# Input loading, block-number packing and the final normalisation pipeline of the GNN kernel, split into earlier-starting pieces

A Trainium2 kernel in raw Bass, reviewed for correctness before it was run.

## The reference

~~~python
import numpy as np
import jax
import jax.numpy as jnp
def _softmax(x, axis=-1):
    return jax.nn.softmax(x, axis=axis)
def _gelu(x):
    return jax.nn.gelu(x, approximate=True)
def _silu(x):
    return jax.nn.silu(x)
def _sigmoid(x):
    return jax.nn.sigmoid(x)
def _layernorm(x, axis=-1, eps=1e-05):
    m = jnp.mean(x, axis=axis, keepdims=True)
    v = jnp.var(x, axis=axis, keepdims=True)
    return (x - m) / jnp.sqrt(v + eps)
def _scatter_add(tgt, idx, src, axis=0):
    return tgt.at[idx].add(src)
def _segment_sum(src, seg, n):
    return jax.ops.segment_sum(src, seg, n)
kernel_name = 'mk_gnn_resnorm_d1_gnn_r8_02b777'
def setup_inputs(seed: int=0):
    np.random.seed(seed)
    _w = jnp.asarray
    def _rec_inputs():
        import jax
        import jax.numpy as jnp
        _gk = jax.random.key(seed)
        x = -0.000202 + 1 * jax.random.normal(jax.random.fold_in(_gk, 1), (12500, 128), jnp.float32)
        src = jax.random.randint(jax.random.fold_in(_gk, 2), (400000,), 0, 12500, jnp.int32)
        dst = jnp.minimum((12500 * jax.random.uniform(jax.random.fold_in(_gk, 3), (400000,)) ** 2.0).astype(jnp.int32), 99999)
        _o = jnp.argsort(dst, stable=True)
        src = src[_o]
        dst = dst[_o]
        return (x, src, dst)
    x, src, dst = _rec_inputs()
    def _L0_gnn_setup():
        import jax, jax.numpy as jnp
        import numpy as np
        N_NODES = 6250
        N_EDGES = 100000
        D_MODEL = 128
        N_HEAD = 8
        key = jax.random.key(seed)
        k1, k2, k3, k4, k5 = jax.random.split(key, 5)
        scale = 1.0 / np.sqrt(D_MODEL)
        return {'embeds': jax.random.normal(k1, (N_NODES, D_MODEL), dtype=jnp.float32), 'edge_index': jax.random.randint(k2, (2, N_EDGES), 0, N_NODES, dtype=jnp.int64), 'qTrans': jax.random.normal(k3, (D_MODEL, D_MODEL), dtype=jnp.float32) * scale, 'kTrans': jax.random.normal(k4, (D_MODEL, D_MODEL), dtype=jnp.float32) * scale, 'vTrans': jax.random.normal(k5, (D_MODEL, D_MODEL), dtype=jnp.float32) * scale, 'ln_scale': jnp.ones((D_MODEL,), dtype=jnp.float32), 'ln_bias': jnp.zeros((D_MODEL,), dtype=jnp.float32)}
    _L0_gnn_all = _L0_gnn_setup()
    _L0_gnn_in = {k: v for k, v in _L0_gnn_all.items() if k in ('qTrans', 'kTrans', 'vTrans', 'ln_scale', 'ln_bias')}
    del _L0_gnn_all
    return {'x': x, 'src': src, 'dst': dst, 'L0_gnn_qTrans': _L0_gnn_in['qTrans'], 'L0_gnn_kTrans': _L0_gnn_in['kTrans'], 'L0_gnn_vTrans': _L0_gnn_in['vTrans'], 'L0_gnn_ln_scale': _L0_gnn_in['ln_scale'], 'L0_gnn_ln_bias': _L0_gnn_in['ln_bias']}
def reference(x, src, dst, L0_gnn_qTrans, L0_gnn_kTrans, L0_gnn_vTrans, L0_gnn_ln_scale, L0_gnn_ln_bias):
    import jax
    import jax.numpy as jnp
    def _L0_gnn_ref(embeds, edge_index, qTrans, kTrans, vTrans, ln_scale, ln_bias):
        import jax, jax.numpy as jnp
        import numpy as np
        N_NODES = 6250
        N_EDGES = 100000
        D_MODEL = 128
        N_HEAD = 8
        rows = edge_index[0]
        cols = edge_index[1]
        n, d = embeds.shape
        e = rows.shape[0]
        h = N_HEAD
        hd = d // h
        rowEmbeds = embeds[rows]
        colEmbeds = embeds[cols]
        q = (rowEmbeds @ qTrans).reshape(e, h, hd)
        k = (colEmbeds @ kTrans).reshape(e, h, hd)
        v = (colEmbeds @ vTrans).reshape(e, h, hd)
        att = jnp.einsum('ehd,ehd->eh', q, k)
        att = jnp.clip(att, -10.0, 10.0)
        expAtt = jnp.exp(att)
        attNorm = jax.ops.segment_sum(expAtt, rows, num_segments=n)[rows]
        att = expAtt / (attNorm + 1e-08)
        resEdges = (att[:, :, None] * v).reshape(e, d)
        res = jax.ops.segment_sum(resEdges, rows, num_segments=n)
        res = res + embeds
        mu = jnp.mean(res, axis=-1, keepdims=True)
        var = jnp.var(res, axis=-1, keepdims=True)
        out = (res - mu) * jax.lax.rsqrt(var + 1e-06) * ln_scale + ln_bias
        return out
    edge_index = jnp.stack([src, dst])
    x = _layernorm(x + _L0_gnn_ref(x, edge_index, L0_gnn_qTrans, L0_gnn_kTrans, L0_gnn_vTrans, L0_gnn_ln_scale, L0_gnn_ln_bias), axis=-1)
    return x
_drawn_inputs = setup_inputs
def setup_inputs(seed=0):
    import zlib
    import numpy as np
    out = dict(_drawn_inputs(seed))
    spreads = {'L0_gnn_ln_scale': (1.0, 0.2), 'L0_gnn_ln_bias': (0.0, 0.1)}
    factors = {}
    for name, (base, spread) in spreads.items():
        noise = np.random.default_rng([zlib.crc32(name.encode()), seed]).standard_normal(out[name].shape)
        drawn = base * np.exp(spread * noise) if base else spread * noise
        out[name] = jnp.asarray(drawn.astype(out[name].dtype))
    for name, factor in factors.items():
        out[name] = (out[name] * factor).astype(out[name].dtype)
    return out
~~~

## The kernel before

This version passed the check below.

Parts that the change does not touch are left out, as marked.

~~~python
import concourse.bass as bass
from concourse import mybir
from contextlib import ExitStack
P = 128
NODES, EDGES, D, H = 12500, 400000, 128, 8
HD = D // H
NB = -(-NODES // P)
TAIL = NODES - (NB - 1) * P
SIDE = 4096
LOG_P, LOG_ALL = 7, 19
EP = EDGES // P
EGROUPS = -(-EP // P)
GROUPS = EGROUPS + 1
CHG, CHUNKS = 4, 7
assert EP * P == EDGES and NB * (P - 1) <= P * P
assert CHG * (CHUNKS - 1) < EGROUPS and GROUPS <= CHG * CHUNKS and GROUPS * P <= SIDE and GROUPS * P * P <= 1 << LOG_ALL
LOC_SHIFT, BLK_SHIFT = 14, 22
KEY_BASE = 1 << 29
SENT_BIT = 1 << LOC_SHIFT
FILLER = KEY_BASE - (1 << BLK_SHIFT) + SENT_BIT
G = 4
FULL = (EDGES + NB * (P - 1)) // P
TILES = -(-FULL // G) * G
QUADS = TILES // G
ITERS = -(-QUADS // 4)
WD = D + H
KV = 2 * D
CH = 512
XC = 7
NCH = NB // XC
assert NCH * XC == NB
def flat(t, part_elems, off, dims, rows=P):
    dims = [d for d in dims if d[1] > 1] or [[1, 1]]
    return bass.AP(t, off, [[part_elems, rows]] + dims)
def bcast(v):
    return bass.AP(v.tensor, v.offset, [[0, P], [1, D]])
def build(nc, x, src, dst, wq, wk, wv, ln_scale, ln_bias, out):
    f32, bf16, i32 = mybir.dt.float32, mybir.dt.bfloat16, mybir.dt.int32
    ALU, ACT, AX = mybir.AluOpType, mybir.ActivationFunctionType, mybir.AxisListType
    ET = mybir.EngineType
    ctx = ExitStack()
    with ctx:
        def sb(name, shape, dt):
            return ctx.enter_context(nc.sbuf_tensor(name, shape, dt))
        def sem(name):
            return ctx.enter_context(nc.semaphore(name))
        kv_dram = nc.dram_tensor("kv_rows", [NB * P, KV], f32, kind="Internal").ap()
# ... lines 48 to 70 left out
        src_in = acc[:, 0:EP].bitcast(i32)
        dst_in = acc[:, SIDE:SIDE + EGROUPS * P].bitcast(i32)
        junk = acc[:, 2 * SIDE:2 * SIDE + (EP + 1) // 2].bitcast(bf16)
        assert 2 * SIDE + (EP + 1) // 2 <= NB * WD
        xs = kv[:, :, :, :].rearrange("p a b c -> p (a b c)")[:, 0:2 * XC * D].rearrange("p (s b d) -> p s b d", s=2, b=XC)
        kv_out_buf = wgt[:, :, :, :].rearrange("p a b c -> p (a b c)")[:, 0:2 * KV].rearrange("p (s c) -> p s c", s=2)
# ... lines 77 to 79 left out
        kv_flat = kv[:, :, :, :].rearrange("p a b c -> p (a b c)")
        blk_parts = [blk_pack[:, :]] + [v[0:1, 0:QUADS] for v in (
            keys[:, SIDE - QUADS:SIDE].bitcast(i32),
            onehot32[:, :, :].rearrange("p a b -> p (a b)").bitcast(i32),
            wgt[:, :, :, :].rearrange("p a b c -> p (a b c)").bitcast(i32))]
        assert QUADS <= 2 * G * P and TILES + QUADS <= SIDE
        small = kv_flat[:, 2 * XC * D:4 * G * KV]
        tri, cols_f, below, at_u, low_v, diff = (small[:, n * P:(n + 1) * P] for n in range(6))
        few_f, few_i = small[:, 6 * P:6 * P + 8], small[:, 6 * P + 8:6 * P + 16].bitcast(i32)
        psum = ctx.enter_context(nc.psum_tensor("psum", [P, 8 * CH], f32))
        def bank(n):
            return psum[:, n * CH:(n + 1) * CH]
        consts = sem("consts")
        const_v = sem("const_v")
        src_in_s, dst_in_s = sem("src_loaded"), sem("dst_loaded")
        w_in, tail_in = sem("w_loaded"), sem("x_tail_loaded")
        x_in = [sem("x_loaded_0"), sem("x_loaded_1")]
        settled_p, settled_v = sem("settled_pool"), sem("settled_dve")
        chain_v = sem("dve_step")
        chain_p = sem("pool_step")
        counted = sem("counted")
        sent_v, sent_pe = sem("sentinels_by_dve"), sem("sentinels_by_pe")
        xt_psum, xt_sb, proj, qkv_sb, q_stored = (sem(n) for n in ("xt_psum", "xt_sb", "projected", "kv_in_sbuf", "q_in_sbuf"))
        kv_out = [sem("kv_stored_0"), sem("kv_stored_1")]
        c_sorted, c_flipped, c_moved = sem("chunk_sorted"), sem("chunk_flipped"), sem("chunk_moved")
        decoded = sem("decoded")
        acc_zero = sem("acc_zero")
        ring_ready, oh_ready, t_ready, ohT_ready, oh32_ready = (sem(n) for n in ("ring_ready", "onehot_ready", "transposed", "onehotT_ready", "onehot32_ready"))
        q_ready, seg_ready, exp_ready = sem("q_gathered"), sem("seg_summed"), sem("exp_ready")
        att_done, w_done, acc_done = sem("att_clipped"), sem("weighted"), sem("accumulated")
        gathered = [sem(f"kv_gathered_{n}") for n in range(4)]
        xf_in = [sem(f"x_again_{n}") for n in range(4)]
        sc_in = sem("scale_loaded")
        stored = [sem(f"out_stored_{n}") for n in range(4)]
        chain_1, chain_2 = sem("first_norm_step"), sem("second_norm_step")
        var1, std1, coef1, norm1, res2, var2, std2, coef2, norm2 = (sem(n) for n in (
            "var1", "std1", "coef1", "norm1", "res2", "var2", "std2", "coef2", "norm2"))
        block = ctx.enter_context(nc.Block())
        def side(buf):
            return buf * SIDE
        PROJECT_AT = range(16, 23)
        ALL_DOWN = "down"
        FIRST_COUNTS = 28
        COUNTS_AFTER = {1: 6, 3: 6, 4: 2, 5: 6, 6: 3, 7: 6, 8: 4, 9: 6, 10: 5, 11: 6, 12: 6, 13: 6, 14: 7}
        SENT_FLIP = 15
        SENT_PHASE = 17
        assert 1 << (SENT_PHASE - 1 - 2 * LOG_P) <= EGROUPS and (EGROUPS - 1) % (1 << (SENT_PHASE - 1 - 2 * LOG_P)) == 0
        def plan():
            steps = [("T", k, j) for k in range(1, LOG_P + 1) for j in range(k - 1, -1, -1)]
            for k in range(LOG_P + 1, LOG_ALL + 1):
                n = 2 * (k - LOG_P - 1)
                steps.append(("flip", n, k))
                steps += [("R", k, j) for j in range(k - 1, LOG_P - 1, -1)]
                if k < LOG_ALL:
                    steps.append(("flip", n + 1, k))
                    steps += [("T", k, j) for j in range(LOG_P - 1, -1, -1)]
            return steps
        PLAN = plan()
        def groups_in(k):
            return GROUPS if k >= SENT_PHASE else EGROUPS
        def negated_group(k, g):
            return 2 * LOG_P <= k < LOG_ALL and bool(g >> (k - 2 * LOG_P) & 1)
        def flip_chunks(n):
            k = LOG_P + 1 + n // 2
            total = groups_in(k if n % 2 else k - 1)
            order = {LOG_ALL: [0, 4, 1, 5, 2, 6, 3], LOG_ALL - 1: [0, 2, 1, 3, 4, 6, 5]}.get(k, range(CHUNKS)) if n % 2 == 0 else range(CHUNKS)
            return [(c * CHG, min(CHG, total - c * CHG)) for c in order]
        def buffers():
            at, found = 0, []
# ... lines 149 to 152 left out
        BUF = buffers()
        FLIPS = [(s, PLAN[s][1], PLAN[s][2]) for s in range(len(PLAN)) if PLAN[s][0] == "flip"]
        NTR = len(FLIPS)
        END = BUF[-1]
        IDX = 1 - END
        tiles_i = keys[:, side(END):side(END) + TILES].bitcast(i32)
        idx_i = keys[:, side(IDX):side(IDX) + TILES].bitcast(i32)
        def quad_columns(q):
            both = keys[:, :].bitcast(i32).rearrange("p (two c) -> p two c", two=2)
            return both[:, :, bass.ds(q * G, G)]
        FIRST_IS_IDX = IDX == 0
        R_IDX, R_LOC = (0, 1) if FIRST_IS_IDX else (1, 0)
        def seg(j, t):
            return bank(4 + 2 * (j % 2) + t // 2)[:, (t % 2) * WD:(t % 2 + 1) * WD]
        CLAMPED = "each packed block is the minimum of itself and NB - 1, taken on the chip"
        def has(q):
            return not isinstance(q, int) or q < QUADS
        def packed_blocks(engine, first_quad, n):
            return nc.values_load_multi_w_load_instructions(blk_pack[0:1, bass.ds(first_quad, n)], engines=(engine,),
                                                            min_val=0, max_val=(1 << G * LOG_P) - 1,
                                                            skip_runtime_bounds_check_because=CLAMPED)[1]
        def places(packed, width):
            fields = [(packed >> (LOG_P * t)) & (P - 1) if t < G - 1 else packed >> (LOG_P * t) for t in range(G)]
            return [nc.snap(nc.s_assert_within(f, 0, NB - 1, skip_runtime_bounds_check_because=CLAMPED) * width)
                    for f in fields]
        STEPS_1, STEPS_2 = 7, 3
        FIN = NCH
        SLOT = SIDE // 2
        def res(u):
            return keys[:, u * SLOT:u * SLOT + XC * D].rearrange("p (b d) -> p b d", b=XC)
        def res_b(u):
            return keys[:, u * SLOT + XC * D:u * SLOT + 2 * XC * D].rearrange("p (b d) -> p b d", b=XC)
        STAT = 21
        assert 2 * XC * D + XC * STAT <= SLOT
        def stat(u):
            return keys[:, u * SLOT + 2 * XC * D:u * SLOT + 2 * XC * D + XC * STAT].rearrange("p (b s) -> p b s", b=XC)
        xs4 = kv_flat[:, 0:4 * XC * D].rearrange("p (s b d) -> p s b d", s=4, b=XC)
        scale_bc = prod[:, 0:D]
        bias_bc = prod[:, D:2 * D]
        @block.sync
        def _(sp):
            for t, into, done in ((src, src_in, src_in_s), (dst, dst_in[:, 0:EP], dst_in_s)):
                sp.dma_start(into, t.rearrange("(p c) -> p c", p=P)).then_inc(done, 16)
            for n, w in enumerate((wq, wk, wv)):
                sp.dma_start(w_all[:, n * D:(n + 1) * D], w).then_inc(w_in, 16)
            sp.wait_ge(consts, 1)
            sp.dma_start(x_tail[0:TAIL, :], x[(NB - 1) * P:NODES, :]).then_inc(tail_in, 16)
            def load_x(c, nblocks, into, slot, done):
                rows = x[bass.ds(c * XC * P, nblocks * P), :]
                sp.dma_start(into[:, slot, 0:nblocks, :], rows.rearrange("(b p) d -> p b d", p=P)).then_inc(done, 16)
            load_x(0, XC, xs, 0, x_in[0])
            load_x(1, XC, xs, 1, x_in[1])
            def prep(i, last, before_last):
                for u in range(2 * XC):
                    b = i * (2 * XC) + u
                    sp.wait_ge(qkv_sb, b + 1)
                    sp.dma_start(kv_dram[bass.ds(b * P, P), :], kv_out_buf[:, u % 2, :]).then_inc(kv_out[u % 2], 16)
                    if u % XC == XC - 1 and not last:
                        c = 2 * i + (2 if u < XC else 3)
                        sp.wait_ge(xt_psum, b + 1)
                        n = XC - 1 if before_last and u >= XC else XC
                        load_x(c, n, xs, u // XC, x_in[u // XC])
            with sp.Fori(0, NCH // 2 - 2) as i:
                prep(i, False, False)
            prep(NCH // 2 - 2, False, True)
            prep(NCH // 2 - 1, True, False)
            sp.wait_ge(w_done, QUADS)
            sp.dma_start(scale_bc, bcast(ln_scale)).then_inc(sc_in, 16)
            sp.dma_start(bias_bc, bcast(ln_bias)).then_inc(sc_in, 16)
            def load_again(c, u, full, old):
                if old:
                    sp.wait_ge(res2, c - 3)
                rows = XC if full else XC - 1
                load_x(c, rows, xs4, u, xf_in[u])
                if not full:
                    sp.dma_start(xs4[0:TAIL, u, XC - 1, :], x[(NB - 1) * P:NODES, :]).then_inc(xf_in[u], 16)
            def store(c, u, full):
                sp.wait_ge(norm2, c + 1)
                rows = XC if full else XC - 1
                to = out[bass.ds(c * XC * P, rows * P), :]
                sp.dma_start(to.rearrange("(b p) d -> p b d", p=P), res(u)[:, 0:rows, :]).then_inc(stored[u], 16)
                if not full:
                    sp.dma_start(out[(NB - 1) * P:NODES, :], res(u)[0:TAIL, XC - 1, :]).then_inc(stored[u], 16)
            for c in range(4):
                load_again(c, c, True, False)
            with sp.Fori(0, FIN // 4 - 1) as i:
                for u in range(4):
                    store(i * 4 + u, u, True)
# ... lines 241 to 245 left out
            for u in range(4):
                sp.wait_ge(stored[u], 16 * len(range(u, FIN, 4)) + (16 if (FIN - 1) % 4 == u else 0))
        @block.gpsimd
        def _(pool):
# ... lines 250 to 281 left out
            for s in range(2):
                pool.wait_ge(kv_out[s], 16 * (NB // 2))
            def gather(i, first):
                for j in range(4):
                    q = i * 4 + j
# ... lines 287 to 303 left out
            def final(i, slots):
                for u in range(slots):
                    c = 4 * i + u
                    n = c * 2 + base
                    pool.wait_ge(chain_1, c * STEPS_1 + 4)
                    pool.tensor_tensor(xs4[:, u, :, :], xs4[:, u, :, :], bc(bias_bc), ALU.add).then_inc(chain_p, 1)
                    pool.wait_ge(norm1, c + 1)
                    pool.tensor_tensor(res_b(u), res_b(u), bc(scale_bc), ALU.mult).then_inc(chain_p, 1)
                    pool.wait_ge(chain_p, n + 2)
                    pool.tensor_tensor(res_b(u), res_b(u), xs4[:, u, :, :], ALU.add).then_inc(res2, 1)
# ... lines 314 to 317 left out
        def _(act):
# ... lines 319 to 324 left out
            with act.Fori(0, 2) as i:
                for u in range(FIRST_COUNTS // 2):
                    count(i * (FIRST_COUNTS // 2) + (u + 1))
            def pair(g, u, first):
                b0 = g * (2 * XC) + 2 * u
                for h in range(2):
# ... lines 331 to 367 left out
            assert t == NB
            act.wait_ge(decoded, 1)
            def copy_ring(q, j, gathers):
                if gathers is not None:
# ... lines 372 to 390 left out
            for q in range(4):
                copy_ring(q, q, None)
            act.wait_ge(decoded, 2)
            for q in range(3):
                move_T(q, q, q < 2)
            exps(0, 0, True)
            def steps(i, first):
                for j in range(4):
                    s = i * 4 + j
# ... lines 400 to 411 left out
            steps(ITERS - 1, False)
            def root(u, o, var, std, c):
                act.wait_ge(var, c + 1)
                act.activation(stat(u)[:, :, o + 2], stat(u)[:, :, o + 1], ACT.Sqrt).then_inc(std, 1)
            def normalise(u, o, coef, norm, c, a, b):
                act.wait_ge(coef, c + 1)
                for k in range(XC):
                    ins = act.activation(b[:, k, :], a[:, k, :], ACT.Identity, scale=stat(u)[:, k, o + 3:o + 4],
                                         bias=stat(u)[:, k, o + 4:o + 5])
                ins.then_inc(norm, 1)
            def final(i, slots, old, new):
                for u in range(slots):
                    c, v = 4 * i + u, (u + 2) % 4
# ... lines 425 to 441 left out
        def _(pe):
            pe.wait_ge(consts, 2)
            def pair(g, u, first, last):
                b0 = g * (2 * XC) + 2 * u
                x14 = kv_flat[:, 0:2 * XC * D]
# ... lines 447 to 451 left out
                for h in range(2):
                    pe.wait_ge(xt_sb, b0 + h + 1)
                    if not first:
                        pe.wait_ge(qkv_sb, b0 + h - 1)
                    pe.matmul(bank(2 + h)[:, 0:3 * D], xT[:, h, :], w_all[:, :], start=True, stop=True).then_inc(proj, 1)
            def project(g):
                pe.wait_ge(x_in[0], 16 * g + 16)
# ... lines 459 to 462 left out
            def sentinels():
                own = bank(CHUNKS)
                pe.wait_ge(sent_v, 1)
                pe.matmul(own[0:NB, 0:1], diff[:, 0:NB], ones[:, 0:1], start=True, stop=True).then_inc(sent_pe, 1)
                pe.wait_ge(sent_v, 2)
                pe.matmul(own[0:NB, 0:1], tri[0:NB, 0:NB], few_f[0:NB, 0:1], start=True, stop=True).then_inc(sent_pe, 1)
                pe.wait_ge(sent_v, 3)
                pe.matmul(own[:, P:2 * P], ones[0:NB, :], below[0:NB, :], start=True, stop=False)
                pe.matmul(own[:, P:2 * P], low_v[0:NB, :], at_u[0:NB, :], start=False, stop=True).then_inc(sent_pe, 1)
            for s, n, k in FLIPS:
                at = side(BUF[s])
# ... lines 474 to 490 left out
            def transposes(q, j, first2):
                pe.wait_ge(oh_ready, q + 1)
                if not first2:
                    pe.wait_ge(ohT_ready, q - 1)
                for t in range(G):
# ... lines 496 to 498 left out
            def gather_q(q, j, packed, first2):
                at = places(packed, D)
                pe.wait_ge(ohT_ready, q + 1)
                if not first2:
                    pe.wait_ge(att_done, q - 1)
                for t in range(G):
                    ins = pe.matmul(bank(2 + j % 2)[:, t * D:(t + 1) * D], onehotT[:, j % 2, t * P:(t + 1) * P],
                                    q_nodes[:, bass.ds(at[t], D)], start=True, stop=True)
                ins.then_inc(q_ready, 1)
            def segment_sum(q, j, first2):
                pe.wait_ge(w_done, q + 1)
                pe.wait_ge(oh32_ready, q + 1)
                if not first2:
                    pe.wait_ge(acc_done, (q - 1) * G)
                for t in range(G):
                    ins = pe.matmul(seg(j, t), onehot32[:, j % 2, t * P:(t + 1) * P], wgt[:, j % 2, t, :], start=True, stop=True)
                ins.then_inc(seg_ready, 1)
            for q in range(3):
                transposes(q, q, q < 2)
            pe.wait_ge(decoded, 3)
            early = packed_blocks(ET.PE, 0, 2)
            for q in range(2):
                gather_q(q, q, early[q], True)
            def steps(i, first):
                n = sum(has(i * 4 + 2 + j) for j in range(4))
                if n:
                    later = packed_blocks(ET.PE, i * 4 + 2, n)
                for j in range(4):
                    s = i * 4 + j
                    if has(s + 2):
                        gather_q(s + 2, j + 2, later[j], False)
                    if has(s + 3):
                        transposes(s + 3, j + 3, False)
                    if has(s - 1) and not (first and j == 0):
                        segment_sum(s - 1, j + 3, first and j <= 2)
            steps(0, True)
            with pe.Fori(1, ITERS - 2) as i:
                steps(i, False)
            steps(ITERS - 2, False)
            steps(ITERS - 1, False)
            if QUADS % 4 == 0:
                segment_sum(QUADS - 1, 3, False)
        @block.vector
        def _(dve):
            steps_v = [0]
            def link(ins):
                steps_v[0] += 1
                ins.then_inc(chain_v, 1)
                dve.wait_ge(chain_v, steps_v[0])
            dve.memset(dst_in[:, EP:EGROUPS * P], FILLER)
            dve.wait_ge(chain_p, 1)
            for m in range(LOG_P):
                link(dve.tensor_scalar(sign_i[:, m:m + 1], part_no[:, :], m, 1, ALU.logical_shift_right, ALU.bitwise_and))
            dve.tensor_scalar(sign[:, :], sign_i[:, :], -2.0, 1.0, ALU.mult, ALU.add).then_inc(const_v, 1)
            dve.wait_ge(const_v, 1)
            link(dve.tensor_scalar(key_const[:, 0:1], part_no[:, :], 31, KEY_BASE, ALU.logical_shift_left, ALU.bitwise_or))
            link(dve.tensor_scalar(key_const[:, 1:2], part_no[:, :], 31, None, ALU.logical_shift_left))
            first, other = (keys[:, side(b):side(b) + EGROUPS * P].bitcast(i32) for b in (BUF[0], 1 - BUF[0]))
            dve.tensor_scalar(first[:, EP:], dst_in[:, EP:], key_const[:, 1:2], None, ALU.bitwise_or)
            dve.wait_ge(src_in_s, 16)
            link(dve.tensor_scalar(other[:, 0:EP], src_in, LOC_SHIFT + 1, key_const[:, 0:1], ALU.logical_shift_left, ALU.bitwise_or))
            dve.wait_ge(dst_in_s, 16)
            link(dve.tensor_tensor(first[:, 0:EP], other[:, 0:EP], dst_in[:, 0:EP], ALU.bitwise_or))
            def compare(to, at, o, dist, dims, down, negated=False):
                first_op, second_op = (ALU.max, ALU.min) if down else (ALU.min, ALU.max)
                a, b = (flat(keys, 2 * SIDE, at + o + h, dims) for h in (0, dist))
                low, high = (flat(keys, 2 * SIDE, to + o + h, dims) for h in (0, dist))
                if negated:
                    dve.scalar_tensor_tensor(low, b, -1.0, a, ALU.mult, first_op)
                    return dve.scalar_tensor_tensor(high, b, -1.0, a, ALU.mult, second_op)
                dve.tensor_tensor(low, a, b, first_op)
                return dve.tensor_tensor(high, a, b, second_op)
            def exchange(to, at, k, j, g0, ng, negated=False):
                o, n, d = g0 * P, ng * P, 1 << j
                if k is not None and k != ALL_DOWN:
                    hi, rest = [2 << k, n >> (k + 1)], [[2 * d, 1 << (k - 1 - j)], [1, d]]
                    if negated or (k - 1 - j > 0 and j > 0 and hi[1] > 1):
                        for start, down in ((0, False), (1 << k, True)):
                            ins = compare(to, at, o + start, d, [hi] + rest, down, negated)
                        return ins
                    dims = [hi, [1 << k, 2]] + rest
                    a, b = (flat(keys, 2 * SIDE, at + o + h, dims) for h in (0, d))
                    dve.tensor_tensor(flat(keys, 2 * SIDE, to + o, [hi, [(1 << k) + d, 2]] + rest), a, b, ALU.min)
                    return dve.tensor_tensor(flat(keys, 2 * SIDE, to + o + d, [hi, [(1 << k) - d, 2]] + rest), a, b, ALU.max)
                down = k == ALL_DOWN
                whole, rest = divmod(n, 2 * d)
# ... lines 585 to 588 left out
                if both:
                    ins = compare(to, at, o, d, [[1, both]], down)
                if min(rest, d) > both:
                    ins = dve.tensor_copy(keys[:, to + o + both:to + o + min(rest, d)], keys[:, at + o + both:at + o + min(rest, d)])
                return ins
            def sentinels(part):
                own = bank(CHUNKS)
                if part == 0:
                    dve.wait_ge(consts, 2)
                    dve.wait_ge(counted, NB - 1)
                    dve.tensor_tensor(diff[:, 0:NB], cnt[:, 0:NB], cnt[:, 1:NB + 1], ALU.subtract).then_inc(sent_v, 1)
                    return
                dve.wait_ge(sent_pe, part)
                i, f = few_i[0:NB, :], few_f[0:NB, :]
                if part == 1:
                    link(dve.tensor_scalar(i[:, 0:1], own[0:NB, 0:1], 0.5, None, ALU.mult))
                    link(dve.tensor_scalar(i[:, 0:1], i[:, 0:1], P - 1, None, ALU.bitwise_and))
                    link(dve.tensor_scalar(i[:, 0:1], i[:, 0:1], -1.0, float(P), ALU.mult, ALU.add))
# ... lines 607 to 658 left out
            by_quad = tiles_i[0:1, :].rearrange("p (q g) -> p g q", g=G)
            def decode(lo, hi, n):
                for t in range(G):
                    dve.tensor_scalar(blk_parts[t][:, lo:hi], by_quad[:, t, lo:hi], BLK_SHIFT, P - 1, ALU.logical_shift_right, ALU.bitwise_and)
                cols = slice(lo * G, hi * G)
                link(dve.tensor_scalar(idx_i[:, cols], tiles_i[:, cols], (1 << LOC_SHIFT) - 1, None, ALU.bitwise_and))
                dve.tensor_scalar(tiles_i[:, cols], tiles_i[:, cols], LOC_SHIFT, 2 * P - 1, ALU.logical_shift_right,
                                  ALU.bitwise_and).then_inc(decoded, 1)
                dve.wait_ge(decoded, n)
            for n in range(2):
                dve.wait_ge(kv_out[n], 16 * (NB // 2))
            decode(0, 4, 1)
            decode(4, QUADS, 2)
            def onehots(q, j, first):
                dve.wait_ge(ring_ready, q + 1)
                if not first:
                    dve.wait_ge(t_ready, q - 3)
                    dve.wait_ge(oh32_ready, q - 3)
# ... lines 677 to 680 left out
            def products(q, j, arrived):
# ... lines 682 to 684 left out
                ps = bank(2 + j % 2).rearrange("p (g d) -> p g d", g=G)
                dve.tensor_tensor(p, kv[:, j % 4, :, 0:D], ps, ALU.mult).then_inc(chain_v, 1)
            def reduce_heads(q, j):
                dve.wait_ge(chain_v, base_v + 2 * q + 1)
                dve.tensor_reduce(att[:, j % 2, :], prod[:, :].rearrange("p (gh e) -> p gh e", e=HD), AX.X, ALU.add
                                  ).then_inc(chain_v, 1)
            def clip(q, j):
                dve.wait_ge(chain_v, base_v + 2 * q + 2)
                dve.tensor_scalar(att[:, j % 2, :], att[:, j % 2, :], -10.0, 10.0, ALU.max, ALU.min).then_inc(att_done, 1)
            def weight(q, j):
                dve.wait_ge(exp_ready, q + 1)
                w = wgt[:, j % 2, :, 0:D].rearrange("p g (h e) -> p g h e", h=H)
                v = kv[:, j % 4, :, D:KV].rearrange("p g (h e) -> p g h e", h=H)
                e = wgt[:, j % 2, :, D:WD].unsqueeze(3).to_broadcast([P, G, H, HD])
                dve.tensor_tensor(w, v, e, ALU.mult).then_inc(w_done, 1)
            def accumulate(q, j, t, at, first):
                if t == 0:
                    dve.wait_ge(seg_ready, q + 1)
                if not (first and t == 0):
                    dve.wait_ge(acc_done, q * G + t)
                a = acc[:, bass.ds(at[t], WD)]
                dve.tensor_tensor(a, a, seg(j, t), ALU.add).then_inc(acc_done, 1)
            for q in range(3):
                onehots(q, q, True)
            for t in range(G):
                part = blk_parts[t]
                link(dve.tensor_scalar(part, part, float(NB - 1), float(1 << LOG_P * t), ALU.min, ALU.mult))
                if t:
                    ins = dve.tensor_tensor(blk_parts[0], blk_parts[0], part, ALU.bitwise_or)
                    if t < G - 1:
                        link(ins)
            ins.then_inc(decoded, 1)
            dve.wait_ge(decoded, 3)
            base_v = steps_v[0]
            dve.wait_ge(acc_zero, 1)
            products(0, 0, 16 * G)
            reduce_heads(0, 0)
            clip(0, 0)
            def steps(i, first):
                for j in range(4):
                    s = i * 4 + j
                    old = has(s - 2) and not (first and j < 2)
                    new = has(s + 1)
                    if has(s - 1) and not (first and j == 0):
                        weight(s - 1, j + 3)
                    if has(s + 3):
                        onehots(s + 3, j + 3, first and j == 0)
                    if j == 0:
                        start = 0 if first else i * 4 - 2
                        packed = packed_blocks(ET.DVE, start, 2 if first else sum(has(start + n) for n in range(4)))
                    if old:
                        at = places(packed[j - 2 if first else j], WD)
                    if new:
                        products(s + 1, j + 1, (i + (j + 1) // 4) * (16 * G) + 16 * G)
                    def add(t):
                        if old:
                            accumulate(s - 2, j + 2, t, at, first and j == 2)
                    add(0)
                    if new:
                        reduce_heads(s + 1, j + 1)
                    add(1)
                    if new:
                        clip(s + 1, j + 1)
                    add(2)
                    add(3)
            steps(0, True)
            with dve.Fori(1, ITERS - 2) as i:
                steps(i, False)
            steps(ITERS - 2, False)
            steps(ITERS - 1, False)
            left = [q for q in (QUADS - 2, QUADS - 1) if q >= 4 * ITERS - 2]
            if QUADS % 4 == 0:
                weight(QUADS - 1, 3)
            if left:
                packed = packed_blocks(ET.DVE, left[0], len(left))
            for n, q in enumerate(left):
                at = places(packed[n], WD)
                for t in range(G):
                    accumulate(q, q % 4, t, at, False)
            dve.wait_ge(acc_done, QUADS * G)
            def bn(u, a, o, chain):
                for b in range(XC):
                    ins = dve.bn_stats(stat(u)[:, b, o - 6:o], a[:, b, :])
                ins.then_inc(chain, 1)
            def aggregate(u, o, chain, n):
                dve.wait_ge(chain, n)
                dve.sem_inc(settled_v, 1)
                for b in range(XC):
                    ins = dve.bn_aggr(stat(u)[:, b, o:o + 2], stat(u)[:, b, o - 6:o])
                ins.then_inc(chain, 1)
            def add_eps(u, o, eps, chain, n, done):
                dve.wait_ge(chain, n)
                dve.tensor_scalar(stat(u)[:, :, o + 1], stat(u)[:, :, o + 1], eps, None, ALU.add).then_inc(done, 1)
            def inverse(u, o, std, chain, c):
                dve.wait_ge(std, c + 1)
                dve.reciprocal(stat(u)[:, :, o + 3], stat(u)[:, :, o + 2]).then_inc(chain, 1)
            def shift(u, o, coef, chain, n):
                dve.wait_ge(chain, n)
                dve.scalar_tensor_tensor(stat(u)[:, :, o + 4], stat(u)[:, :, o], -1.0, stat(u)[:, :, o + 3],
                                         ALU.mult, ALU.mult).then_inc(coef, 1)
            def step(c, u, i, old, new, extra):
                v = (u + 2) % 4
                n1, n2 = c * STEPS_1, (c - 2) * STEPS_2
                if new:
                    sums = acc[:, bass.ds(c * (XC * WD), XC * WD)].rearrange("p (b w) -> p b w", b=XC)
                    recip = stat(u)[:, :, 12:12 + H]
                    dve.tensor_scalar(recip, sums[:, :, D:WD], 1e-8, None, ALU.add).then_inc(chain_1, 1)
                if old:
                    dve.wait_ge(res2, c - 1)
                    bn(v, res_b(v), 16, chain_2)
                if new:
                    dve.wait_ge(chain_1, n1 + 1)
                    dve.reciprocal(recip, recip).then_inc(chain_1, 1)
                if old:
                    aggregate(v, 16, chain_2, n2 + 1)
                if new:
                    if i is not None:
                        dve.wait_ge(stored[u], 16 * i)
                    dve.wait_ge(chain_1, n1 + 2)
                    dve.tensor_tensor(res(u).rearrange("p b (h e) -> p b h e", h=H),
                                      sums[:, :, 0:D].rearrange("p b (h e) -> p b h e", h=H),
                                      recip.unsqueeze(3).to_broadcast([P, XC, H, HD]), ALU.mult).then_inc(chain_1, 1)
                if old:
                    add_eps(v, 16, 1e-5, chain_2, n2 + 2, var2)
                if new:
                    dve.wait_ge(chain_1, n1 + 3)
                    dve.wait_ge(xf_in[u], 16 * ((0 if i is None else i) + 1) + extra)
                    dve.tensor_tensor(res(u), res(u), xs4[:, u, :, :], ALU.add).then_inc(chain_1, 1)
                    dve.wait_ge(chain_1, n1 + 4)
                    bn(u, res(u), 6, chain_1)
                if old:
                    inverse(v, 16, std2, chain_2, c - 2)
                if new:
                    aggregate(u, 6, chain_1, n1 + 5)
                if old:
                    shift(v, 16, coef2, chain_2, n2 + 3)
                if new:
                    add_eps(u, 6, 1e-6, chain_1, n1 + 6, var1)
                    inverse(u, 6, std1, chain_1, c)
                    shift(u, 6, coef1, chain_1, n1 + 7)
            for c in range(4):
                step(c, c, None, c >= 2, True, 0)
            with dve.Fori(1, FIN // 4) as i:
                for u in range(4):
                    step(4 * i + u, u, i, True, True, 0)
            for c in range(FIN // 4 * 4, FIN):
                step(c, c % 4, FIN // 4, True, True, 16 if c == FIN - 1 else 0)
            for c in (FIN, FIN + 1):
                step(c, c % 4, None, True, False, 0)
_INS = ["x", "src", "dst", "L0_gnn_qTrans", "L0_gnn_kTrans", "L0_gnn_vTrans", "L0_gnn_ln_scale", "L0_gnn_ln_bias"]
POOL_CONSTS = 10
def kernel(**inputs):
    import numpy as _np
    import concourse.bacc as _bacc
    from concourse import mybir as _mybir
    from concourse.bass_utils import run_bass_kernel_spmd as _run
    nc = _bacc.Bacc("TRN2", target_bir_lowering=False, num_devices=1)
    arrays, args = {}, []
    for name in _INS:
        a = _np.ascontiguousarray(inputs[name])
        arrays[f"in_{name}"] = a
        args.append(nc.dram_tensor(f"in_{name}", a.shape, _mybir.dt.from_np(a.dtype), kind="ExternalInput").ap())
    args.append(nc.dram_tensor("out_0", (NODES, D), _mybir.dt.float32, kind="ExternalOutput").ap())
# ... lines 848 to 851 left out
~~~

## The change

The change shortens stalls in three places. The `dst` load is cut into two column halves, so the Vector engine can build sort keys from the first half while the second is on its way. Block packing is cut so that TensorE can start on the first eight quads early. In the final normalisation the first-norm reciprocal and shift of a chunk move into the next chunk's step, and the reciprocals of the two norms get their own semaphores, `inv1` and `inv2`, so the Vector engine idles less waiting for ScalarE's square root.

~~~diff
--- before.py
+++ after.py
@@ -111,8 +111,9 @@
         xf_in = [sem(f"x_again_{n}") for n in range(4)]
         sc_in = sem("scale_loaded")
         stored = [sem(f"out_stored_{n}") for n in range(4)]
         chain_1, chain_2 = sem("first_norm_step"), sem("second_norm_step")
+        inv1, inv2 = sem("inverse_1"), sem("inverse_2")
         var1, std1, coef1, norm1, res2, var2, std2, coef2, norm2 = (sem(n) for n in (
             "var1", "std1", "coef1", "norm1", "res2", "var2", "std2", "coef2", "norm2"))
         block = ctx.enter_context(nc.Block())
         def side(buf):
@@ -174,9 +175,9 @@
         def places(packed, width):
             fields = [(packed >> (LOG_P * t)) & (P - 1) if t < G - 1 else packed >> (LOG_P * t) for t in range(G)]
             return [nc.snap(nc.s_assert_within(f, 0, NB - 1, skip_runtime_bounds_check_because=CLAMPED) * width)
                     for f in fields]
-        STEPS_1, STEPS_2 = 7, 3
+        STEPS_1, STEPS_2 = 6, 2
         FIN = NCH
         SLOT = SIDE // 2
         def res(u):
             return keys[:, u * SLOT:u * SLOT + XC * D].rearrange("p (b d) -> p b d", b=XC)
@@ -191,9 +192,11 @@
         bias_bc = prod[:, D:2 * D]
         @block.sync
         def _(sp):
             for t, into, done in ((src, src_in, src_in_s), (dst, dst_in[:, 0:EP], dst_in_s)):
-                sp.dma_start(into, t.rearrange("(p c) -> p c", p=P)).then_inc(done, 16)
+                rows = t.rearrange("(p c) -> p c", p=P)
+                for cols in (slice(0, EP),) if t is src else (slice(0, EP // 2), slice(EP // 2, EP)):
+                    sp.dma_start(into[:, cols], rows[:, cols]).then_inc(done, 16)
             for n, w in enumerate((wq, wk, wv)):
                 sp.dma_start(w_all[:, n * D:(n + 1) * D], w).then_inc(w_in, 16)
             sp.wait_ge(consts, 1)
             sp.dma_start(x_tail[0:TAIL, :], x[(NB - 1) * P:NODES, :]).then_inc(tail_in, 16)
@@ -531,8 +534,9 @@
                         transposes(s + 3, j + 3, False)
                     if has(s - 1) and not (first and j == 0):
                         segment_sum(s - 1, j + 3, first and j <= 2)
             steps(0, True)
+            pe.wait_ge(decoded, 4)
             with pe.Fori(1, ITERS - 2) as i:
                 steps(i, False)
             steps(ITERS - 2, False)
             steps(ITERS - 1, False)
@@ -556,10 +560,11 @@
             first, other = (keys[:, side(b):side(b) + EGROUPS * P].bitcast(i32) for b in (BUF[0], 1 - BUF[0]))
             dve.tensor_scalar(first[:, EP:], dst_in[:, EP:], key_const[:, 1:2], None, ALU.bitwise_or)
             dve.wait_ge(src_in_s, 16)
             link(dve.tensor_scalar(other[:, 0:EP], src_in, LOC_SHIFT + 1, key_const[:, 0:1], ALU.logical_shift_left, ALU.bitwise_or))
-            dve.wait_ge(dst_in_s, 16)
-            link(dve.tensor_tensor(first[:, 0:EP], other[:, 0:EP], dst_in[:, 0:EP], ALU.bitwise_or))
+            for n, cols in enumerate((slice(0, EP // 2), slice(EP // 2, EP))):
+                dve.wait_ge(dst_in_s, 16 * n + 16)
+                link(dve.tensor_tensor(first[:, cols], other[:, cols], dst_in[:, cols], ALU.bitwise_or))
             def compare(to, at, o, dist, dims, down, negated=False):
                 first_op, second_op = (ALU.max, ALU.min) if down else (ALU.min, ALU.max)
                 a, b = (flat(keys, 2 * SIDE, at + o + h, dims) for h in (0, dist))
                 low, high = (flat(keys, 2 * SIDE, to + o + h, dims) for h in (0, dist))
@@ -705,17 +710,20 @@
                 a = acc[:, bass.ds(at[t], WD)]
                 dve.tensor_tensor(a, a, seg(j, t), ALU.add).then_inc(acc_done, 1)
             for q in range(3):
                 onehots(q, q, True)
-            for t in range(G):
-                part = blk_parts[t]
-                link(dve.tensor_scalar(part, part, float(NB - 1), float(1 << LOG_P * t), ALU.min, ALU.mult))
-                if t:
-                    ins = dve.tensor_tensor(blk_parts[0], blk_parts[0], part, ALU.bitwise_or)
-                    if t < G - 1:
-                        link(ins)
-            ins.then_inc(decoded, 1)
-            dve.wait_ge(decoded, 3)
+            def pack(lo, hi, n):
+                for t in range(G):
+                    part = blk_parts[t][:, lo:hi]
+                    link(dve.tensor_scalar(part, part, float(NB - 1), float(1 << LOG_P * t), ALU.min, ALU.mult))
+                    if t:
+                        ins = dve.tensor_tensor(blk_pack[:, lo:hi], blk_pack[:, lo:hi], part, ALU.bitwise_or)
+                        if t < G - 1:
+                            link(ins)
+                ins.then_inc(decoded, 1)
+                dve.wait_ge(decoded, n)
+            pack(0, 8, 3)
+            pack(8, QUADS, 4)
             base_v = steps_v[0]
             dve.wait_ge(acc_zero, 1)
             products(0, 0, 16 * G)
             reduce_heads(0, 0)
@@ -774,55 +782,60 @@
                 ins.then_inc(chain, 1)
             def add_eps(u, o, eps, chain, n, done):
                 dve.wait_ge(chain, n)
                 dve.tensor_scalar(stat(u)[:, :, o + 1], stat(u)[:, :, o + 1], eps, None, ALU.add).then_inc(done, 1)
-            def inverse(u, o, std, chain, c):
+            def inverse(u, o, std, inv, c):
                 dve.wait_ge(std, c + 1)
-                dve.reciprocal(stat(u)[:, :, o + 3], stat(u)[:, :, o + 2]).then_inc(chain, 1)
-            def shift(u, o, coef, chain, n):
-                dve.wait_ge(chain, n)
+                dve.reciprocal(stat(u)[:, :, o + 3], stat(u)[:, :, o + 2]).then_inc(inv, 1)
+            def shift(u, o, inv, coef, c):
+                dve.wait_ge(inv, c + 1)
                 dve.scalar_tensor_tensor(stat(u)[:, :, o + 4], stat(u)[:, :, o], -1.0, stat(u)[:, :, o + 3],
                                          ALU.mult, ALU.mult).then_inc(coef, 1)
             def step(c, u, i, old, new, extra):
-                v = (u + 2) % 4
+                v, w = (u + 2) % 4, (u + 3) % 4
+                previous = c <= FIN if isinstance(c, int) else True
+                previous = previous and not (isinstance(c, int) and c == 0)
                 n1, n2 = c * STEPS_1, (c - 2) * STEPS_2
                 if new:
                     sums = acc[:, bass.ds(c * (XC * WD), XC * WD)].rearrange("p (b w) -> p b w", b=XC)
                     recip = stat(u)[:, :, 12:12 + H]
                     dve.tensor_scalar(recip, sums[:, :, D:WD], 1e-8, None, ALU.add).then_inc(chain_1, 1)
+                if previous:
+                    inverse(w, 6, std1, inv1, c - 1)
+                if new:
+                    dve.wait_ge(chain_1, n1 + 1)
+                    dve.reciprocal(recip, recip).then_inc(chain_1, 1)
+                if previous:
+                    shift(w, 6, inv1, coef1, c - 1)
                 if old:
                     dve.wait_ge(res2, c - 1)
                     bn(v, res_b(v), 16, chain_2)
-                if new:
-                    dve.wait_ge(chain_1, n1 + 1)
-                    dve.reciprocal(recip, recip).then_inc(chain_1, 1)
-                if old:
-                    aggregate(v, 16, chain_2, n2 + 1)
                 if new:
                     if i is not None:
                         dve.wait_ge(stored[u], 16 * i)
                     dve.wait_ge(chain_1, n1 + 2)
                     dve.tensor_tensor(res(u).rearrange("p b (h e) -> p b h e", h=H),
                                       sums[:, :, 0:D].rearrange("p b (h e) -> p b h e", h=H),
                                       recip.unsqueeze(3).to_broadcast([P, XC, H, HD]), ALU.mult).then_inc(chain_1, 1)
                 if old:
-                    add_eps(v, 16, 1e-5, chain_2, n2 + 2, var2)
+                    aggregate(v, 16, chain_2, n2 + 1)
                 if new:
                     dve.wait_ge(chain_1, n1 + 3)
                     dve.wait_ge(xf_in[u], 16 * ((0 if i is None else i) + 1) + extra)
                     dve.tensor_tensor(res(u), res(u), xs4[:, u, :, :], ALU.add).then_inc(chain_1, 1)
+                if old:
+                    add_eps(v, 16, 1e-5, chain_2, n2 + 2, var2)
+                if new:
                     dve.wait_ge(chain_1, n1 + 4)
                     bn(u, res(u), 6, chain_1)
                 if old:
-                    inverse(v, 16, std2, chain_2, c - 2)
+                    inverse(v, 16, std2, inv2, c - 2)
                 if new:
                     aggregate(u, 6, chain_1, n1 + 5)
                 if old:
-                    shift(v, 16, coef2, chain_2, n2 + 3)
+                    shift(v, 16, inv2, coef2, c - 2)
                 if new:
                     add_eps(u, 6, 1e-6, chain_1, n1 + 6, var1)
-                    inverse(u, 6, std1, chain_1, c)
-                    shift(u, 6, coef1, chain_1, n1 + 7)
             for c in range(4):
                 step(c, c, None, c >= 2, True, 0)
             with dve.Fori(1, FIN // 4) as i:
                 for u in range(4):
~~~

## The check

The check is the build for the chip, then a run in the instruction-level simulator with its race detector on. The run must end, and the outputs must be finite and agree with the reference within bounds. The ways it can end:

A. it passes
B. a data race: two accesses to the same memory (SBUF, PSUM or DRAM) that nothing orders, a PSUM bank conflict among them
C. a semaphore race: a wait that different increments can meet, or an increment or clear that is not ordered with a wait and can change what the wait sees
D. deadlock or hang: instructions wait on each other for ever, whether the build finds the cycle, the simulator stops, or the run times out
E. NaN or inf turns up in an output or on the way
F. wrong values: finite, but they differ from the reference by more than the check allows
G. a read of memory that was never written or still holds another tile's data, or an access out of bounds
H. the build refuses the kernel: no space, an operand or instruction that the hardware rules do not allow, or a check of the builder such as low-precision accumulation
I. the chip stops the program with an error

## The review, before the run

**`dst` load (least trusted).** SP now issues two DMAs back to back. One covers columns 0..1561 and the other 1562..3124 (`EP` = 3125). Both end in `.then_inc(done, 16)` on the same `dst_in_s`, and nothing waits between them.

The Vector engine then runs `dve.wait_ge(dst_in_s, 16 * n + 16)`. It waits for 16, reads the first half, waits for 32 and reads the second.

With both DMAs in flight, 16 does not identify the first. The Trainium skill's page "DMA: Bandwidth & Descriptors" says completion is not FIFO per issuing engine. It also says two in-flight DMAs on one semaphore can satisfy the lower wait before the earlier one has landed. Only 32 is unambiguous. The first OR, into `first[:, cols]`, therefore reads `dst_in[:, 0:1562]` with no sure order after its writer.

Other shared DMA semaphores whose waits are visible avoid this, for example:
- A further `x_in` load is issued only after `xt_psum` shows the previous one was consumed.
- The last `xf_in` wait adds `extra` = 16, so both loads are counted.
- The last `stored` wait adds 16 in the same way.

**Second reader of `dst`.** **A possible second reader of `dst`.** ScalarE's `count` is left out of the listing. `junk` holds `EP` bf16 values and `cnt` feeds the sentinel counts, but the listing does not show whether `count` reads `dst_in[:, 0:EP]`. Before the change `dst_in_s` never exceeded 16, and no ScalarE line changes. If `count` does read it and its guard is a wait for 16, it now admits reads of a half still being written. That would be a data race on top of the semaphore fault.

**Packing.** `decoded` goes 1, 2 (decode), 3 (`pack(0, 8, 3)`), 4 (`pack(8, QUADS, 4)`), all from the Vector engine in order.
- TensorE after 3 loads quads 0..1 and, in `steps(0, True)`, quads 2..5, all below 8.
- The loop's first load is 6..9, behind `pe.wait_ge(decoded, 4)`.
- The Vector engine itself waits for 4 before `products(0, ...)`, so TensorE's `att_done` waits close no cycle.
- `QUADS` is 806, so the scratch in `onehot32` and `wgt` stays live through the second pack. `exps(0, 0, True)` presumably waits on `att_done`, which follows both packs.
- The writer of `onehot32` is not shown. A guard of `decoded` 3 there would be too early, but ScalarE's visible waits are 1 and 2, so it probably writes after `exps`.
- `base_v` is taken after both packs, so the extra `link` steps are counted.

**Normalisation counts.**
- `chain_1` now gets add, reciprocal, multiply, add, bn and aggregate: 6, matching `STEPS_1`. Pool's `c * STEPS_1 + 4` still means the residual add is done.
- `chain_2` gets bn and aggregate: 2, matching `STEPS_2`.
- `FIN` is 14. First-norm inverses run in steps 1..14 and second-norm inverses in steps 2..15, 14 each. `previous` is false at 0 and 15.
- `shift` waits for `inv1` ≥ c for chunk c-1, and `inv2` ≥ c-1 for chunk c-2. Both match.

**Normalisation reuse.**
- `w = (u + 3) % 4` is the slot of chunk c-1.
- Shift column 10 overlaps `bn` columns 10..15, but that slot's second bn waits for `res2`, after ScalarE used the shift.
- `recip` columns 12..19 are rewritten in step c+4. The Vector engine's `std2` wait in step c+3 follows ScalarE's second normalise of chunk c, assuming that is in ScalarE step c+2.

**Normalisation deadlock.** In step c the order is `var2`, `std2`, `coef2`, `var1`. Step c+1 then consumes `std1` and gives `coef1` before waiting for `res2` of chunk c-1. Any ScalarE order that worked before still advances.

**Build and numerics.** Slices, dtypes and operators are unchanged in kind. The halves are legal shapes, and two more semaphores are cheap. The arithmetic is unchanged.

The doubt left is whether the detector treats DMAs from one queue as ordered. If it does, the Vector engine's halves are clean and ScalarE's read, if there is one, decides.

A 12%, B 24%, C 56%, D 2%, E 1%, F 2%, G 2%, H 1%, I 0%.

Forecast: C

## The result

The version failed with a semaphore race.

~~~text
SemaphoreRace: DVE (I-4622) waits for semaphore $103 dst_loaded >= 16, which can be met by SP (I-53) (incremented it to 16) and also by SP (I-54) (incremented it to 32): on hardware the wait may pass after either.
~~~

## The repair

A later version passed the same check. Against the failing version:

~~~diff
--- before.py
+++ after.py
@@ -85,19 +85,20 @@
         assert QUADS <= 2 * G * P and TILES + QUADS <= SIDE
         small = kv_flat[:, 2 * XC * D:4 * G * KV]
         tri, cols_f, below, at_u, low_v, diff = (small[:, n * P:(n + 1) * P] for n in range(6))
         few_f, few_i = small[:, 6 * P:6 * P + 8], small[:, 6 * P + 8:6 * P + 16].bitcast(i32)
         psum = ctx.enter_context(nc.psum_tensor("psum", [P, 8 * CH], f32))
         def bank(n):
             return psum[:, n * CH:(n + 1) * CH]
         consts = sem("consts")
         const_v = sem("const_v")
-        src_in_s, dst_in_s = sem("src_loaded"), sem("dst_loaded")
+        src_in_s, dst_in_s = sem("src_loaded"), [sem("dst_loaded_0"), sem("dst_loaded_1")]
+        HALVES = (slice(0, EP // 2), slice(EP // 2, EP))
         w_in, tail_in = sem("w_loaded"), sem("x_tail_loaded")
         x_in = [sem("x_loaded_0"), sem("x_loaded_1")]
         settled_p, settled_v = sem("settled_pool"), sem("settled_dve")
         chain_v = sem("dve_step")
         chain_p = sem("pool_step")
         counted = sem("counted")
         sent_v, sent_pe = sem("sentinels_by_dve"), sem("sentinels_by_pe")
         xt_psum, xt_sb, proj, qkv_sb, q_stored = (sem(n) for n in ("xt_psum", "xt_sb", "projected", "kv_in_sbuf", "q_in_sbuf"))
         kv_out = [sem("kv_stored_0"), sem("kv_stored_1")]
@@ -186,22 +187,21 @@
         STAT = 21
         assert 2 * XC * D + XC * STAT <= SLOT
         def stat(u):
             return keys[:, u * SLOT + 2 * XC * D:u * SLOT + 2 * XC * D + XC * STAT].rearrange("p (b s) -> p b s", b=XC)
         xs4 = kv_flat[:, 0:4 * XC * D].rearrange("p (s b d) -> p s b d", s=4, b=XC)
         scale_bc = prod[:, 0:D]
         bias_bc = prod[:, D:2 * D]
         @block.sync
         def _(sp):
-            for t, into, done in ((src, src_in, src_in_s), (dst, dst_in[:, 0:EP], dst_in_s)):
-                rows = t.rearrange("(p c) -> p c", p=P)
-                for cols in (slice(0, EP),) if t is src else (slice(0, EP // 2), slice(EP // 2, EP)):
-                    sp.dma_start(into[:, cols], rows[:, cols]).then_inc(done, 16)
+            sp.dma_start(src_in, src.rearrange("(p c) -> p c", p=P)).then_inc(src_in_s, 16)
+            for cols, done in zip(HALVES, dst_in_s):
+                sp.dma_start(dst_in[:, cols], dst.rearrange("(p c) -> p c", p=P)[:, cols]).then_inc(done, 16)
             for n, w in enumerate((wq, wk, wv)):
                 sp.dma_start(w_all[:, n * D:(n + 1) * D], w).then_inc(w_in, 16)
             sp.wait_ge(consts, 1)
             sp.dma_start(x_tail[0:TAIL, :], x[(NB - 1) * P:NODES, :]).then_inc(tail_in, 16)
             def load_x(c, nblocks, into, slot, done):
                 rows = x[bass.ds(c * XC * P, nblocks * P), :]
                 sp.dma_start(into[:, slot, 0:nblocks, :], rows.rearrange("(b p) d -> p b d", p=P)).then_inc(done, 16)
             load_x(0, XC, xs, 0, x_in[0])
             load_x(1, XC, xs, 1, x_in[1])
@@ -555,20 +555,20 @@
                 link(dve.tensor_scalar(sign_i[:, m:m + 1], part_no[:, :], m, 1, ALU.logical_shift_right, ALU.bitwise_and))
             dve.tensor_scalar(sign[:, :], sign_i[:, :], -2.0, 1.0, ALU.mult, ALU.add).then_inc(const_v, 1)
             dve.wait_ge(const_v, 1)
             link(dve.tensor_scalar(key_const[:, 0:1], part_no[:, :], 31, KEY_BASE, ALU.logical_shift_left, ALU.bitwise_or))
             link(dve.tensor_scalar(key_const[:, 1:2], part_no[:, :], 31, None, ALU.logical_shift_left))
             first, other = (keys[:, side(b):side(b) + EGROUPS * P].bitcast(i32) for b in (BUF[0], 1 - BUF[0]))
             dve.tensor_scalar(first[:, EP:], dst_in[:, EP:], key_const[:, 1:2], None, ALU.bitwise_or)
             dve.wait_ge(src_in_s, 16)
             link(dve.tensor_scalar(other[:, 0:EP], src_in, LOC_SHIFT + 1, key_const[:, 0:1], ALU.logical_shift_left, ALU.bitwise_or))
-            for n, cols in enumerate((slice(0, EP // 2), slice(EP // 2, EP))):
-                dve.wait_ge(dst_in_s, 16 * n + 16)
+            for cols, loaded in zip(HALVES, dst_in_s):
+                dve.wait_ge(loaded, 16)
                 link(dve.tensor_tensor(first[:, cols], other[:, cols], dst_in[:, cols], ALU.bitwise_or))
             def compare(to, at, o, dist, dims, down, negated=False):
                 first_op, second_op = (ALU.max, ALU.min) if down else (ALU.min, ALU.max)
                 a, b = (flat(keys, 2 * SIDE, at + o + h, dims) for h in (0, dist))
                 low, high = (flat(keys, 2 * SIDE, to + o + h, dims) for h in (0, dist))
                 if negated:
                     dve.scalar_tensor_tensor(low, b, -1.0, a, ALU.mult, first_op)
                     return dve.scalar_tensor_tensor(high, b, -1.0, a, ALU.mult, second_op)
                 dve.tensor_tensor(low, a, b, first_op)
~~~

## Why

**The fault.** The change splits the `dst` load into two DMAs that share one semaphore:

`for cols in (slice(0, EP),) if t is src else (slice(0, EP // 2), slice(EP // 2, EP)):`
`sp.dma_start(into[:, cols], rows[:, cols]).then_inc(done, 16)`

For `dst`, `done` is `dst_in_s`, created as `sem("dst_loaded")`. SP issues both DMAs with no wait between them, so both can be in flight at once.

The Vector engine tells the halves apart by value alone: `dve.wait_ge(dst_in_s, 16 * n + 16)`. That is 16 before it reads columns 0..1561 and 32 before it reads columns 1562..3124.

**How the message comes about.** The semaphore starts at 0 and each DMA adds 16.
- The wait for 32 needs both increments, so it has one meaning.
- The wait for 16 needs one increment's worth, and nothing orders the second increment after that wait. The second DMA's contribution can therefore help to meet it.

The tool names this case. DVE (I-4622) waits for `dst_loaded >= 16`. SP (I-53) took the semaphore to 16 in the run and SP (I-54) took it to 32. These are the two `dst` DMAs, the only increments of that semaphore.

The version before had a single DMA on `dst_in_s`, so 16 was both its final value and unambiguous.

**What the repair changes.** It makes `dst_in_s` a list of two semaphores, `dst_loaded_0` and `dst_loaded_1`. SP pairs each half with its own in `for cols, done in zip(HALVES, dst_in_s):`. The Vector engine waits with `dve.wait_ge(loaded, 16)` on the semaphore of the half it is about to read.

Each semaphore now has one incrementer, and 16 is its final value. The wait can only mean that this half has fully landed. That is a cure rather than a way to quiet the check, and it keeps the overlap between loading the second half and building keys from the first.

`HALVES` as a shared name and the unrolled `src` load are tidying.

**What the fault is not.** The repair touches neither `pack`, `decoded`, `inv1`, `inv2`, `STEPS_1`, `STEPS_2` nor the reordered `step`, and the version with them passed. They play no part in the failure.

No ScalarE line changes either, although `dst_in_s` became a list. So nothing left out there waited on it as a single semaphore.

A smaller repair would wait for 32 before either half (not run). It gives up the overlap that the split was meant to buy.

**Not settled.** The message says what could happen on hardware. It does not show that the Vector engine read stale bytes in the simulator, nor what output the failing version would have given.

## On a chip

Yes, it could do harm: each DMA's 16 counts are posted by engines that finish independently, so fast engines' counts for the second half can make up 16 while a slow engine's share of the first half is still landing, and the keys for those partitions would be built from stale `dst`. This rests on the Trainium skill's page "DMA: Bandwidth & Descriptors", which reports stale partitions on trn2 from two in-flight DMAs on one semaphore. How often this kernel's timing would expose it is not known: the version was not run on a chip, and the Vector engine first waits for `src` and shifts it, which gives the first half more time to land.

## The review in hindsight

The review named the cause and the letter. The deciding step was to set "nothing waits between them" beside the wait `16 * n + 16`, and to conclude that "With both DMAs in flight, 16 does not identify the first."

Comparing other shared DMA semaphores (`x_in`, `xf_in`, `stored`) helped, since each avoids an ambiguous intermediate value by a wait between DMAs or by waiting for the total.

Its remaining doubt, "whether the detector treats DMAs from one queue as ordered", is answered by the message for the increments of these two DMAs on one semaphore: the wait "may pass after either".

The worry over ScalarE's `count` concerned left-out lines and was stated conditionally. The repair closes it: `dst_in_s` becomes a list and no ScalarE line changes.

The counts worked out for `pack` and for the normalisation steps agree with the later version, which kept those parts and passed.

## What to carry to other kernels

When one DMA is split into several so that a consumer can start early, give each piece its own semaphore. While the pieces are in flight together, a wait below their total on a shared semaphore does not identify which piece has landed. On a shared semaphore, check that each wait value counts every DMA on it that may have been issued by the time of the wait, or that each further DMA is issued after a wait on the earlier one has passed. Issuing the pieces from one engine in order does not replace this.
